# A change to a kernel

A Trainium2 kernel in raw Bass. Each change is traced through the code before it is run; then its result is given, and at the end why.

## The inputs

From the reference program:

~~~python
kernel_name = 'mk_gnn_preln_d2_gnn_r32_9e51b2'
~~~

The reference program's inputs, by name, type and shape:

~~~text
x: float32 [3125, 256]
src: int32 [53125]
dst: int32 [53125]
edge_attr_64: float32 [53125, 64]
edge_weight: float32 [53125]
L0_gnn_W_in: float32 [256, 256]
L0_gnn_b_in: float32 [256]
L0_gnn_W1: float32 [3, 256, 256]
L0_gnn_b1: float32 [3, 256]
L0_gnn_g1: float32 [3, 256]
L0_gnn_be1: float32 [3, 256]
L0_gnn_W2: float32 [3, 256, 256]
L0_gnn_b2: float32 [3, 256]
L0_gnn_g_out: float32 [3, 256]
L0_gnn_b_out: float32 [3, 256]
L1_gnn_eps: float32 []
L1_gnn_ee_w1: float32 [64, 256]
L1_gnn_ee_b1: float32 [256]
L1_gnn_ee_w2: float32 [256, 256]
L1_gnn_ee_b2: float32 [256]
L1_gnn_w1: float32 [256, 1024]
L1_gnn_b1: float32 [1024]
L1_gnn_g1: float32 [1024]
L1_gnn_be1: float32 [1024]
L1_gnn_w2: float32 [1024, 1024]
L1_gnn_b2: float32 [1024]
L1_gnn_g2: float32 [1024]
L1_gnn_be2: float32 [1024]
L1_gnn_w3: float32 [1024, 256]
L1_gnn_b3: float32 [256]
L1_gnn_bn_g: float32 [256]
L1_gnn_bn_b: float32 [256]
~~~

## The kernel

This version passes the check below. Parts that the changes do not touch are left out, as marked.

~~~python
from contextlib import ExitStack
import concourse.bass as bass
from concourse import mybir
F32 = mybir.dt.float32
BF16 = mybir.dt.bfloat16
I32 = mybir.dt.int32
ALU = mybir.AluOpType
ACT = mybir.ActivationFunctionType
AX = mybir.AxisListType
ds = bass.ds
P = 128
N = 3125
D = 256
DH = D // P
NB = -(-N // P)
NP = NB * P
LASTR = N - (NB - 1) * P
E = 53125
EP = 125
ET = E // EP
CH = 4
TC = -(-ET // CH)
ETP = CH * TC
NBP = NB + 1
EA = 64
KC = 4
KR = -(-(-(-E // P)) // KC)
KT = KC * KR
assert (KT - 1) * P < E <= KT * P
WIN = NP - P
H = 5
EB = 4
Q = 4
RING = Q * H
HOT = 2 * H
NT = -(-(E + NB * (P - 1)) // P)
NT = -(-NT // RING) * RING
NI = NT // RING
assert KT <= NT - RING
SC = 17
SCA = 9
STEPS = ET // SC
G = 5
NG = NB // G
GC = G * P
HC = GC // 2
L = 3
HID = 1024
KH = HID // P
EPS = 1e-5
assert EP * ET == E and ET % SC == 0 and NB == G * NG
def build(nc, t, out):
    with ExitStack() as ctx:
        def sb(name, shape, dt=F32):
            return ctx.enter_context(nc.sbuf_tensor(name, shape, dt))
        def ps(name, shape, dt=F32):
            return ctx.enter_context(nc.psum_tensor(name, shape, dt))
        def sem(name):
            return ctx.enter_context(nc.semaphore(name))
        table = nc.dram_tensor("table", [NP, D], F32, kind="Internal").ap()
        h1_rows = nc.dram_tensor("h1_rows", [NP, D], F32, kind="Internal").ap()
        rec1_d = nc.dram_tensor("rec1_d", [P * NT, 4], F32, kind="Internal").ap()
        rec2_d = nc.dram_tensor("rec2_d", [P * NT, EA], F32, kind="Internal").ap()
        rec3_d = nc.dram_tensor("rec3_d", [P * NT, 4], F32, kind="Internal").ap()
        e2_d = nc.dram_tensor("e2_d", [P, DH * NP], F32, kind="Internal").ap()
        accT = sb("accT", [P, 4, NP])
        x_nm = sb("x_nm", [P, NB, D])
        rec1 = sb("rec1", [P, NT, 4])
        work = sb("work", [P, RING * D + HOT * P + DH * GC])
        ring = work[:, 0:RING * D].rearrange("p (j f) -> p j f", f=D)
        hot = work[:, RING * D:RING * D + HOT * P].rearrange("p (j f) -> p j f", f=P)
        stT = work[:, RING * D + HOT * P:].rearrange("p (m c) -> p m c", m=DH)
        stF = work[:, RING * D + HOT * P:]
        stR = stF.rearrange("p (b f) -> p b f", f=D)
        mlp = work[:, 0:4 * HID]
        stN = sb("stN", [P, G, D])
        W_in = sb("W_in", [P, DH, D])
        W1 = sb("W1", [P, L, DH, D])
        W2 = sb("W2", [P, L, DH, D])
        ee2 = sb("ee2", [P, DH, D])
        ee1 = sb("ee1", [EA + 1, D])
# ... lines 82 to 86 left out
        def carve(parts, cols, dt=F32):
            w = cols if dt != BF16 else -(-cols // 2)
            a = region[0:parts, cur[0]:cur[0] + w]
            cur[0] += w
            assert cur[0] <= region.shape[1]
            return a if dt == F32 else a.bitcast(dt)
        cur2 = [0]
        def carve2(parts, cols, dt=F32):
            w = cols if dt != BF16 else -(-cols // 2)
            a = ring[:, :, :].rearrange("p j f -> p (j f)")[0:parts, cur2[0]:cur2[0] + w]
            cur2[0] += w
            assert cur2[0] <= RING * D
            return a if dt == F32 else a.bitcast(dt)
        OH = carve(EP, NBP * ETP, BF16).rearrange("p (b t) -> p b t", b=NBP)
# ... lines 101 to 116 left out
        U = carve2(TC, CH * ETP, BF16).rearrange("p (c t) -> p c t", c=CH)
# ... lines 118 to 122 left out
        cnt = sb("cnt", [EP, NBP])
# ... lines 124 to 136 left out
        first = sb("first", [KR, KC])
# ... lines 138 to 142 left out
        ident = sb("ident", [P, P])
# ... lines 144 to 159 left out
        LATE = {"L1_gnn_b1": (flat1, 0, HID), "L1_gnn_b3": (flat1, HID, D), "L1_gnn_bn_g": (flat1, HID + D, D),
                "L1_gnn_b2": (flat2, 0, HID), "L1_gnn_bn_b": (flat2, HID, D)}
        COLS = [("L0_gnn_b_in", 1)] + [(f"L0_gnn_{n}", L) for n in ("b1", "g1", "be1", "b2", "g_out", "b_out")] + \
# ... lines 163 to 168 left out
        for n, (flat, o, k) in LATE.items():
# ... lines 170 to 183 left out
        ymv = sb("ymv", [P, 2])
        ysd = sb("ysd", [P, 1])
        yrs = sb("yrs", [P, 1])
        ynb = sb("ynb", [P, 1])
        bank = [ps(f"bank{i}", [P, 512]) for i in range(8)]
        names = """ rows_in rows_done rows_turned flag_done rec2_in e2_out e2_in dve_g e_hot e_mm e_acc gscat_a gscat_b keys_done edges_in x_in fills filled1 filled2 w_in vec_in scat_a scat_b rec1_in
            stN_done tab_done ln_act m_h1 agg_mm m_y agg_summed e_summed m_out m_st consts rec1_copied hots_done pos_sum
            pos_done rec2_copied idx_done dve_c acc_done cnt_done totb_done pad_done
            starts_done ended_done blk_done sort_pe_r sort_dve_r ln_dve tr_done ev_T self_done
            hot_done ev_done bn_stat bn_sd bn_dve init_done mm_done m_mm1 m_mm2 m_z1 m_z2 m_sd1
            m_sd2 m_rs1 m_rs2 m_n1 m_n2 m_mm3 m_sdy late_in aT_done emb_done sort_pe_t
            sort_act_t stT_free st_done app_done wl1_in tr2_done r_done m_blk m_nz1
            m_nz2 m_t1 m_t2 m_a1 m_a2 attr_a attr_b g0 g1 g2 g3 ch0 ch1 ch2 ch3""".split()
        S = {n: sem(n) for n in names}
        block = ctx.enter_context(nc.Block())
        AG = 4
        CR = RING
        AC = H
        YC = 9
        def first_linear_of(l):
            return 1 + 2 * l + (l > 0)
        SUMS = 3
        def dram_T(ap, k):
            return ap.rearrange("(k p) n -> p k n", p=P)
        def tiles_in_order(eng, body):
            with eng.Fori(0, NI - 2) as i:
                body(i, False)
            flag = eng.value_load(general[0:1, 0:1], min_val=0, max_val=1)
            with eng.If(flag):
                with eng.Fori(NI - 2, NI - 1) as i:
                    body(i, False)
                body(NI - 1, True)
            with eng.Else():
                body(NI - 2, True)
        def skewed(eng, parts):
            lead, lag = max(k for k, _ in parts), -min(k for k, _ in parts)
            def step(i):
                for shift, part in parts:
                    if not isinstance(i, int) or 0 <= i + shift < NB:
                        part(i + shift)
            for i in range(-lead, lag):
                step(i)
            with eng.Fori(lag, NB - lead) as i:
                step(i)
            for i in range(NB - lead, NB + lag):
                step(i)
        @block.sync
        def _(sp):
            v = lambda n: t[n].rearrange("(p t) -> p t", p=EP)
            sp.wait_ge(S["keys_done"], 1)
            sp.dma_start(srci[:, 0:ET], v("src")).then_inc(S["edges_in"], 16)
            sp.dma_start(dsti[:, 0:ET], v("dst")).then_inc(S["edges_in"], 16)
            sp.dma_start(wgt[:, 0:ET], v("edge_weight")).then_inc(S["edges_in"], 16)
            sp.dma_start(x_nm[:, 0:NB - 1, :], t["x"][0:(NB - 1) * P, :].rearrange("(b p) f -> p b f", p=P)
                         ).then_inc(S["x_in"], 16)
            sp.dma_start(x_nm[0:LASTR, NB - 1, :], t["x"][(NB - 1) * P:N, :]).then_inc(S["x_in"], 16)
            sp.dma_start(nxt[0:EP - 1, 0:ET], t["dst"][1:1 + (EP - 1) * ET].rearrange("(p t) -> p t", t=ET)
                         ).then_inc(S["rows_in"], 16)
# ... lines 242 to 275 left out
            def store_rows(u):
                with sp.Fori(0, NG) as g:
                    sp.wait_ge(S["stN_done"], NG * u + 1 + g)
                    sp.dma_start(tv[:, ds(g * G, G), :], stN[:, :, :]).then_inc(S["tab_done"], 16)
# ... lines 280 to 312 left out
                def load(i, q):
                    sp.wait_ge(S["e_mm"], H * q + H + i * RING)
                    sp.dma_start(chunk[:, q, :, 0:EA], gv[:, ds(i * Q + q, 1), :, :].rearrange("p a j f -> p (a j) f")
                                 ).then_inc(S[f"ch{q}"], 16)
# ... lines 317 to 349 left out
            def mlp_rows(b, last):
                sp.wait_ge(S["m_y"], YC - 6 + b * 8)
                sp.wait_ge(S["agg_summed"], 1)
                sp.dma_start(h1b, h1_rows[ds(b * P, P), :]).then_inc(S["m_h1"], 16)
                sp.wait_ge(S["m_out"], b + 1)
                if last:
                    sp.dma_start(out[b * P:N, :], y[0:LASTR, :]).then_inc(S["m_st"], 16)
                else:
                    sp.dma_start(out[ds(b * P, P), :], y).then_inc(S["m_st"], 16)
# ... lines 359 to 363 left out
        def _(pool):
            k = [0]
            def c(ins):
                k[0] += 1
                ins.then_inc(S["consts"], 1)
                pool.wait_ge(S["consts"], k[0])
# ... lines 370 to 386 left out
            def scatter(rec, rd, h, done):
                for j in range(*halves[h]):
                    pool.indirect_dma_start(rd[:, :], bass.IndirectOffsetOnAxis(ap=rr1[:, j, 3:4].bitcast(I32), axis=0),
                                            rec[:, j, :], None).then_inc(S[done + "ab"[h]], 16)
# ... lines 391 to 428 left out
            for a in range(AG):
                pool.wait_ge(S["tab_done"], 16 * NG * (a + 1) + 16)
                def gathers(i):
                    for q in range(Q):
                        pool.wait_ge(S["agg_mm"], NT * a + H * q + H + i * RING)
                        idx = (rec1 if a < AG - 1 else rec2)[:, ds(i * RING + q * H, H), 0]
                        pool.nop(nofuse=True)
                        pool.tensor_copy(gidx[:, q * H:q * H + H], idx.bitcast(I32)).then_inc(S["idx_done"], 1)
                        pool.wait_ge(S["idx_done"], NI * Q * a + q + 1 + i * Q)
                        pool.nop(nofuse=True)
                        for j in range(q * H, q * H + H):
                            pool.indirect_dma_start(ring[:, j, :], None, table[:, :],
                                                    bass.IndirectOffsetOnAxis(ap=gidx[:, j:j + 1], axis=0)
                                                    ).then_inc(S[f"g{q}"], 16)
# ... lines 443 to 448 left out
        def _(dve):
            k = {"dve_c": 0, "dve_g": 0}
            def link(ins, name):
                k[name] += 1
                ins.then_inc(S[name], 1)
                dve.wait_ge(S[name], k[name])
# ... lines 455 to 457 left out
            dve.sem_inc(S["m_y"], YC)
            dve.sem_inc(S["m_st"], 16)
            dve.sem_inc(S["tab_done"], 16)
# ... lines 461 to 476 left out
            dve.wait_ge(S["edges_in"], 48)
            dve.wait_ge(S["consts"], 11)
            def sort(s, arr, other, chain):
                c = lambda ins: link(ins, chain)
                m = meta[s]
                c(dve.tensor_scalar(keyi, arr, 7, None, ALU.arith_shift_right))
                c(dve.tensor_copy(keyf, keyi))
                c(dve.memset(keyf[:, ET:ETP], -1.0))
                if s:
                    dve.wait_ge(S["cnt_done"], NBP)
                for b in range(NBP):
                    dve.tensor_scalar(OH[:, b, :], keyf, float(b), None, ALU.is_equal).then_inc(S["hots_done"], 1)
                c(dve.tensor_scalar(low, arr, P - 1, None, ALU.bitwise_and))
                c(dve.tensor_copy(m[:, :, 1], low))
                c(dve.tensor_copy(m[:, :, 0].bitcast(I32), other))
                c(dve.tensor_copy(m[:, :, 2], wgt))
                dve.wait_ge(S["totb_done"], s + 1)
                c(dve.tensor_copy(padi[:, :], bank[0][0:NBP, 0:P]))
                c(dve.tensor_scalar(padi[:, :], padi[:, :], P - 1, None, ALU.add))
                c(dve.tensor_scalar(padi[:, :], padi[:, :], 7, None, ALU.arith_shift_right))
                dve.tensor_scalar(padf[:, :], padi[:, :], float(P), None, ALU.mult).then_inc(S["pad_done"], 1)
                dve.wait_ge(S["starts_done"], s + 1)
                c(dve.tensor_copy(start[:, :], bank[1][:, 0:NBP]))
                c(dve.tensor_copy(end[:, :], bank[2][0:NBP, 0:1]))
                dve.tensor_scalar(ended, blk128, end[:, 0:1], None, ALU.is_ge).then_inc(S["ended_done"], 1)
                c(dve.memset(posf, 0.0))
                for b in range(NBP + 1):
                    if b < NBP:
                        dve.wait_ge(S["sort_pe_r"], NBP * s + b + 1)
                        if b >= 2:
                            dve.wait_ge(S["pos_sum"], NBP * s + b - 1)
                        dve.scalar_tensor_tensor(term[b % 2], bank[6 + b % 2][0:EP, 0:ETP], start[0:EP, b:b + 1],
                                                 OH[:, b, :], ALU.add, ALU.mult).then_inc(S["sort_dve_r"], 1)
                    if b:
                        dve.wait_ge(S["sort_dve_r"], NBP * s + b)
                        if b > 1:
                            dve.wait_ge(S["pos_sum"], NBP * s + b - 1)
                        dve.tensor_tensor(posf, posf, term[(b - 1) % 2], ALU.add).then_inc(S["pos_sum"], 1)
                dve.wait_ge(S["pos_sum"], NBP * (s + 1))
                c(dve.tensor_copy(keyi, posf))
                c(dve.tensor_scalar(low, keyi, P - 1, None, ALU.bitwise_and))
                c(dve.tensor_scalar(keyi, keyi, 7, None, ALU.arith_shift_right))
                dve.scalar_tensor_tensor(m[:, :, 3].bitcast(I32), low, float(NT), keyi, ALU.mult, ALU.add
                                         ).then_inc(S["pos_done"], 1)
                dve.wait_ge(S["blk_done"], s + 1)
                c(dve.tensor_scalar(blkoff[s][:, :], bank[3][0:1, 0:NT], float(NB - 1), float(P), ALU.min, ALU.mult))
                dve.wait_ge(S["pos_done"], s + 1)
# ... lines 524 to 547 left out
            def group_stats(r, g):
                for j in range(G):
                    dve.bn_stats(st[:, ds(g * G + j, 1), :], x_nm[:, ds(g * G + j, 1), :]).then_inc(S["ln_dve"], 1)
            def row_scales(r):
                dve.wait_ge(S["ln_dve"], (2 * r + 1) * NB + r)
                for b in range(NB):
                    dve.bn_aggr(mv[:, b, :], st[:, b, :]).then_inc(S["ln_dve"], 1)
                dve.wait_ge(S["ln_act"], r * (NB + 1) + 1)
                c(dve.reciprocal(rs[:, :], sd[:, :]))
                dve.scalar_tensor_tensor(nb[:, :], mv[:, :, 0], -1.0, rs[:, :], ALU.mult, ALU.mult
                                         ).then_inc(S["ln_dve"], 1)
# ... lines 559 to 583 left out
                                dve.sem_inc(S["stN_done"], 1)
                        else:
                            xs = x_nm[:, ds(g * G + 2 * q, n), :]
                            dve.tensor_tensor(xs, xs, src, ALU.add).then_inc(S["ev_T"], 1)
# ... lines 588 to 597 left out
                def one_hot(i, j):
                    q = j // H
                    if j % H == 0:
                        dve.wait_ge(S[mm], t0 + (q + 1) * H - HOT + CR + i * RING)
                    if first_layer:
                        r = rec1[:, ds(i * RING + j, 1), :]
                        ins = dve.tensor_scalar(hot[:, j % HOT, :], iota[:, :], r[:, 0, 1:2], r[:, 0, 2:3],
                                                ALU.is_equal, ALU.mult)
                    else:
                        ins = dve.tensor_scalar(hot[:, j % HOT, :], iota[:, :], rec2[:, ds(i * RING + j, 1), 1], None,
                                                ALU.is_equal)
                    ins.then_inc(S[hots], 1)
                def first_columns(i, j):
                    return nc.values_load_multi_w_load_instructions(
                        offsets[0:1, ds(i * RING + j, H)], engines=[mybir.EngineType.DVE],
                        min_val=0, max_val=WIN)[1]
                def add(i, j, off):
                    dve.wait_ge(S[mm], t0 + CR + j + 1 + i * RING)
                    dve.wait_ge(S[acc], t0 + granted + j + i * RING)
                    tgt = accT[:, row:row + 2, ds(off, P)]
                    dve.tensor_tensor(tgt, tgt, bank[banks[j % len(banks)]][:, 0:D].rearrange("p (w n) -> p w n", w=2),
                                      ALU.add).then_inc(S[acc], 1)
                for j in range(H):
                    one_hot(0, j)
                def ring_of_adds(i, last):
                    for j in range(RING):
                        if not last or j + H < RING:
                            one_hot(i + (j + H) // RING, (j + H) % RING)
                        if j % H == 0:
                            offs = first_columns(i, j)
                        add(i, j, offs[j % H])
                    if last:
                        dve.wait_ge(S[acc], t0 + granted + RING + i * RING)
# ... lines 631 to 636 left out
                    dve.sem_inc(S["e_summed" if edges else "agg_summed"], 1)
# ... lines 638 to 676 left out
            with dve.Fori(0, NG) as g:
                for j in range(G):
# ... lines 679 to 681 left out
                    dve.tensor_tensor(stN[:, j, :], stF[:, j * D:j * D + D],
                                      rows["L1_gnn_ee_b2"][:, :], ALU.add).then_inc(S["init_done"], 1)
                dve.wait_ge(S["init_done"], G + g * G)
                dve.sem_inc(S["stN_done"], 1)
                for m in range(DH):
                    for hh in range(2):
                        n = 3 if hh == 0 else 2
                        dve.wait_ge(S["tr_done"], 4 * NG + 3 * NG * AG + m * 2 + hh + 1 + g * 4)
                        cols = ds(g * GC + hh * 3 * P, n * P)
                        dve.scalar_tensor_tensor(accT[:, m, cols], bank[4 + m * 2 + hh][:, 0:n * P], eps2[:, 0:1],
                                                 accT[:, 2 + m, cols], ALU.mult, ALU.add).then_inc(S["ev_T"], 1)
                dve.wait_ge(S["ev_T"], 4 * NG + 3 * NG * AG + 4 + g * 4)
                dve.sem_inc(S["self_done"], 1)
            accumulate(AG - 1)
# ... lines 696 to 713 left out
            def mlp_result(b):
                dve.wait_ge(S["m_mm3"], 1 + b)
                dve.wait_ge(S["m_st"], 16 + b * 16)
                dve.tensor_tensor(y, bank[6][:, 0:D], rows["L1_gnn_b3"], ALU.add).then_inc(S["m_y"], 1)
                dve.wait_ge(S["m_h1"], 16 * NG + 16 + b * 16)
                dve.wait_ge(S["m_y"], YC + 1 + b * 8)
                dve.tensor_tensor(y, y, h1b, ALU.add).then_inc(S["m_y"], 1)
                dve.wait_ge(S["m_y"], YC + 2 + b * 8)
                dve.bn_stats(yst[:, :], y).then_inc(S["m_y"], 1)
                dve.wait_ge(S["m_y"], YC + 3 + b * 8)
                dve.nop(nofuse=True)
                dve.bn_aggr(ymv[:, :], yst[:, :]).then_inc(S["m_y"], 1)
                dve.wait_ge(S["m_sdy"], 1 + b)
                dve.reciprocal(yrs[:, :], ysd[:, :]).then_inc(S["m_y"], 1)
                dve.wait_ge(S["m_y"], YC + 5 + b * 8)
                dve.tensor_scalar(y, y, ymv[:, 0:1], yrs[:, 0:1], ALU.subtract, ALU.mult).then_inc(S["m_y"], 1)
                dve.wait_ge(S["m_y"], YC + 6 + b * 8)
                dve.tensor_tensor(y, y, rows["L1_gnn_bn_g"], ALU.mult).then_inc(S["m_y"], 1)
                dve.wait_ge(S["m_y"], YC + 7 + b * 8)
                dve.tensor_tensor(y, y, rows["L1_gnn_bn_b"][:, :], ALU.add).then_inc(S["m_y"], 1)
                dve.wait_ge(S["m_y"], YC + 8 + b * 8)
                dve.scalar_tensor_tensor(y, y, 0.0, x_nm[:, ds(b, 1), :].rearrange("p a f -> p (a f)"), ALU.max,
                                         ALU.add).then_inc(S["m_out"], 1)
            dve.wait_ge(S["late_in"], 16 * len(LATE))
            skewed(dve, ((1, lambda b: mlp_norm(0, b)), (-2, mlp_result), (0, lambda b: mlp_norm(1, b))))
        @block.scalar
        def _(act):
            act.sem_inc(S["ev_done"], 4)
            act.sem_inc(S["aT_done"], 2)
            act.sem_inc(S["emb_done"], 2)
            def sort(s):
                for b in range(NBP):
                    act.wait_ge(S["hots_done"], NBP * s + b + 1)
                    if b:
                        act.wait_ge(S["cnt_done"], NBP * s + b)
                    elif s:
                        act.wait_ge(S["totb_done"], 1)
                    act.activation(junk, OH[:, b, :], ACT.Identity, accum_out=cnt[:, b:b + 1]
                                   ).then_inc(S["cnt_done"], 1)
                with act.Fori(0, NBP // 2) as i:
                    for r in range(2):
                        act.wait_ge(S["sort_pe_t"], NBP * s + r + 1 + i * 2)
                        act.copy(tot[:, r, :, :].rearrange("p c m -> p (c m)"), bank[4 + r][0:TC, 0:CH * EP]
                                 ).then_inc(S["sort_act_t"], 1)
# ... lines 758 to 760 left out
            with act.If(flag):
                sort(1)
            def ln_rows(r):
                act.wait_ge(S["ln_dve"], 2 * NB * (r + 1) + r)
                act.activation(sd[:, :], mv[:, :, 1], ACT.Sqrt, bias=epsc[:, 0:1]).then_inc(S["ln_act"], 1)
                act.wait_ge(S["ln_dve"], (2 * NB + 1) * (r + 1))
                flat = stF
                with act.Fori(0, NG) as g:
                    for j in range(G):
                        if j == 0:
                            act.wait_ge(S["stT_free"], (AG * NG + NG) * r + 1 + g)
                        act.activation(flat[:, j * D:j * D + D], x_nm[:, ds(g * G + j, 1), :], ACT.Relu,
                                       bias=nb[:, ds(g * G + j, 1)], scale=rs[:, ds(g * G + j, 1)]
                                       ).then_inc(S["ln_act"], 1)
            def evacuate(d, buf, name, l):
                with act.Fori(0, NG) as g:
                    for m in range(DH):
                        for hh in range(2):
                            q = m * 2 + hh
                            act.wait_ge(S["mm_done"], 4 * NG * d + q + 1 + g * 4)
                            act.activation(accT[:, buf + m, ds(g * GC + hh * HC, HC)], bank[q][:, 0:HC], ACT.Identity,
                                           bias=vec[name][:, l * DH + m:l * DH + m + 1]).then_inc(S["ev_done"], 1)
            def to_stage(u):
                with act.Fori(0, NG) as g:
                    act.wait_ge(S["stT_free"], NG + NG * u + 1 + g)
                    act.nop(nofuse=True)
                    for m in range(DH):
                        src = accT[:, m, ds(g * GC, GC)]
                        if u:
                            act.activation(stT[:, m, :], src, ACT.Relu, bias=bbi[:, m:m + 1], scale=bsc[:, m:m + 1]
                                           ).then_inc(S["st_done"], 1)
                        else:
                            act.copy(stT[:, m, :], src).then_inc(S["st_done"], 1)
                    act.wait_ge(S["st_done"], 2 * NG * u + 2 + g * 2)
                    if 0 < u < L:
                        act.nop(nofuse=True)
                        for m in range(DH):
                            act.copy(accT[:, m, ds(g * GC, GC)], stT[:, m, :]).then_inc(S["app_done"], 1)
                        act.wait_ge(S["app_done"], 4 * NG * u - 2 * NG + 2 + g * 2)
                    act.sem_inc(S["self_done"], 1)
            def bn_sd(d):
                act.wait_ge(S["bn_stat"], (4 * NG + 2) * (d + 1))
                act.activation(bsd[:, :], bmv[:, :, 1], ACT.Sqrt, bias=epsc[:, 0:1]).then_inc(S["bn_sd"], 1)
            act.wait_ge(S["consts"], 11)
            act.wait_ge(S["x_in"], 32)
            ln_rows(0)
# ... lines 807 to 810 left out
            def copy_turned(i, j):
                act.wait_ge(S["tr2_done"], j + 1 + i * RING)
                act.wait_ge(S["r_done"], j + 1 + i * RING)
                act.copy(aT[:, j % 2, :], bank[2 + j % 2][0:EA + 1, 0:P]).then_inc(S["aT_done"], 1)
            def embed(i, j):
                act.wait_ge(S["r_done"], 2 + j + 1 + i * RING)
                act.wait_ge(S["e_mm"], CR - EB + j + 1 + i * RING)
                act.activation(emb[:, j % EB, :], bank[4 + j % 2][:, 0:D], ACT.Relu).then_inc(S["emb_done"], 1)
            copy_turned(0, 0)
            def ring_of_embeddings(i, last):
                for j in range(RING):
                    if not last or j + 1 < RING:
                        copy_turned(i + (j + 1) // RING, (j + 1) % RING)
                    embed(i, j)
# ... lines 825 to 847 left out
            ln_rows(1)
            act.wait_ge(S["acc_done"], AC + NT * (AG - 1))
            for n in LATE:
                act.dma_start(rows[n], t[n].partition_broadcast(P)).then_inc(S["late_in"], 16)
            pieces = [(w1, "L1_gnn_w1", k) for k in range(DH)] + [(w2, "L1_gnn_w2", k) for k in range(KH)] + \
                     [(w3, "L1_gnn_w3", slice(0, KH))]
            for i, (dest, n, k) in enumerate(pieces):
                act.wait_ge(S["acc_done"], AC + NT * (AG - 1) + (i + 1) * RING)
                act.dma_start(dest[:, k], dram_T(t[n], dest.shape[1])[:, k]).then_inc(S["wl1_in"], 16)
            def block_columns(b):
                if not isinstance(b, int) or b:
                    act.wait_ge(S["m_mm1"], b)
                act.nop(nofuse=True)
                for m in range(DH):
                    act.copy(hblk[:, m, :], accT[:, m, ds(b * P, P)]).then_inc(S["m_blk"], 1)
            def normalise(s, b):
                act.wait_ge(S[("m_z1", "m_z2")[s]], 5 + b * 5)
                act.activation(msd[s][:, :], mmv[s][:, 1:2], ACT.Sqrt, bias=epsc[:, 0:1]
                               ).then_inc(S[("m_sd1", "m_sd2")[s]], 1)
                act.wait_ge(S[("m_n1", "m_n2")[s]], 1 + b)
                act.activation(z[s], z[s], ACT.Identity, bias=mnb[s][:, 0:1], scale=mrs[s][:, 0:1]
                               ).then_inc(S[("m_nz1", "m_nz2")[s]], 1)
            def turned(s, b):
                for kk in range(KH):
                    act.wait_ge(S[("m_t1", "m_t2")[s]], kk // 4 + 1 + b * 2)
                    act.activation(zT[s][:, kk, :], bank[2 + kk // 4][:, kk % 4 * P:kk % 4 * P + P], ACT.Relu,
                                   bias=mvec[("L1_gnn_be1", "L1_gnn_be2")[s]][:, kk:kk + 1],
                                   scale=mvec[("L1_gnn_g1", "L1_gnn_g2")[s]][:, kk:kk + 1]
                                   ).then_inc(S[("m_a1", "m_a2")[s]], 1)
            def result_deviation(b):
                act.wait_ge(S["m_y"], YC + 4 + b * 8)
                act.activation(ysd[:, :], ymv[:, 1:2], ACT.Sqrt, bias=epsc[:, 0:1]).then_inc(S["m_sdy"], 1)
            act.wait_ge(S["agg_summed"], 1)
            skewed(act, ((1, lambda b: normalise(0, b)), (2, block_columns), (-1, lambda b: turned(1, b)),
                         (-2, result_deviation), (1, lambda b: turned(0, b)), (0, lambda b: normalise(1, b))))
        @block.tensor
        def _(pe):
            pe.sem_inc(S["agg_mm"], CR)
            pe.sem_inc(S["e_mm"], CR)
            pe.sem_inc(S["stT_free"], 1)
            pe.sem_inc(S["r_done"], 2)
            pe.wait_ge(S["consts"], 11)
            def sort(s):
                pe.wait_ge(S["cnt_done"], NBP * (s + 1))
                pe.matmul(bank[0][0:NBP, 0:P], cnt[:, :], onesf[0:EP, :], start=True, stop=True).then_inc(S["totb_done"], 1)
                def column_sums(b, r, first=False):
                    if not first:
                        pe.wait_ge(S["sort_act_t"], NBP * s + b - 1)
                    for c in range(CH):
                        ins = pe.matmul(bank[4 + r][0:TC, c * EP:(c + 1) * EP], OH[:, ds(b, 1), c * TC:(c + 1) * TC]
                                        .rearrange("p a t -> p (a t)"), onesb, start=True, stop=True)
                    ins.then_inc(S["sort_pe_t"], 1)
                def ranks(b, r, first=False):
                    if not first:
                        pe.wait_ge(S["sort_dve_r"], NBP * s + b - 1)
                    pe.matmul(bank[6 + r][0:EP, 0:ETP], Lm, OH[:, ds(b, 1), :], start=True, stop=False)
                    pe.wait_ge(S["sort_act_t"], NBP * s + b + 1)
                    for c in range(CH):
                        ins = pe.matmul(bank[6 + r][0:EP, 0:ETP], tot[:, r, c, :], U[:, c, :], start=False,
                                        stop=c == CH - 1)
                    ins.then_inc(S["sort_pe_r"], 1)
                if s:
                    pe.wait_ge(S["pos_done"], 1)
                column_sums(0, 0, True)
                column_sums(1, 1, True)
                pe.wait_ge(S["pad_done"], s + 1)
                pe.matmul(bank[1][:, 0:NBP], padf[:, :], U25[:, :], start=True, stop=True)
                pe.matmul(bank[2][0:NBP, 0:1], V25[:, :], padf[:, 0:1], start=True, stop=True).then_inc(S["starts_done"], 1)
                ranks(0, 0, True)
                pe.wait_ge(S["ended_done"], s + 1)
                pe.matmul(bank[3][0:1, 0:NT], onesf[0:NBP, 0:1], ended, start=True, stop=True).then_inc(S["blk_done"], 1)
                column_sums(2, 0)
                ranks(1, 1, True)
                column_sums(3, 1)
                with pe.Fori(1, NBP // 2 - 1) as i:
                    for r in range(2):
                        ranks(i * 2 + r, r)
                        column_sums(i * 2 + 2 + r, r)
                for b in (NBP - 2, NBP - 1):
                    ranks(b, b % 2)
                pe.wait_ge(S["sort_dve_r"], NBP * (s + 1))
# ... lines 929 to 934 left out
            pe.matmul(bank[3][0:1, 0:KC + 1], onesf[:, 0:1], bad[:, :], start=True, stop=True
                      ).then_inc(S["rows_turned"], 1)
            pe.wait_ge(S["flag_done"], 1)
            flag = pe.value_load(general[0:1, 0:1], min_val=0, max_val=1)
            with pe.If(flag):
                sort(1)
            def rows_to_columns(base_tr, base_ln, base_ev, first):
                flat = stF
                with pe.Fori(0, NG) as g:
                    pe.wait_ge(S["ln_act"], base_ln + G + g * G)
                    if not first:
                        pe.wait_ge(S["ev_T"], base_ev + g * 4)
                    for m in range(DH):
                        for hh in range(2):
                            n = 3 if hh == 0 else 2
                            for j in range(n):
                                jj = hh * 3 + j
                                ins = pe.transpose(bank[4 + m * 2 + hh][:, j * P:j * P + P],
                                                   flat[:, jj * D + m * P:jj * D + m * P + P], ident[:, :])
                            ins.then_inc(S["tr_done"], 1)
                    if first:
                        pe.wait_ge(S["ev_T"], 4 + g * 4)
                    else:
                        pe.wait_ge(S["m_h1"], 16 + g * 16)
                        pe.wait_ge(S["init_done"], G + g * G)
                    pe.wait_ge(S["tr_done"], base_tr + 4 + g * 4)
                    pe.sem_inc(S["stT_free"], 1)
            def linear(d, lhs, buf, ready=None):
                with pe.Fori(0, NG) as g:
                    if ready:
                        pe.wait_ge(S[ready[0]], ready[1] + g * ready[2])
                    for m in range(DH):
                        for hh in range(2):
                            q = m * 2 + hh
                            pe.wait_ge(S["ev_done"], 4 * NG * d + q + 1 + g * 4)
                            for kk in range(DH):
                                ins = pe.matmul(bank[q][:, 0:HC], lhs[:, kk, m * P:m * P + P],
                                                accT[:, buf + kk, ds(g * GC + hh * HC, HC)], start=kk == 0,
                                                stop=kk == DH - 1)
                            ins.then_inc(S["mm_done"], 1)
            def columns_to_rows(u):
                with pe.Fori(0, NG) as g:
                    pe.wait_ge(S["st_done"], 2 * NG * u + 2 + g * 2)
                    pe.wait_ge(S["ev_T"], 4 * NG + 3 * NG * u + g * 3)
                    for q in range(3):
                        for j in range(2 * q, min(2 * q + 2, G)):
                            for m in range(DH):
                                o = (j - 2 * q) * D + m * P
                                ins = pe.transpose(bank[4 + q][:, o:o + P], stT[:, m, j * P:j * P + P], ident[:, :])
                        ins.then_inc(S["tr_done"], 1)
                    pe.wait_ge(S["tr_done"], 4 * NG + 3 * NG * u + 3 + g * 3)
                    if 0 < u < L:
                        pe.wait_ge(S["app_done"], 4 * NG * u - 2 * NG + 2 + g * 2)
                    pe.sem_inc(S["stT_free"], 1)
            def one_hot_products(a):
                def ring_of_products(i, last=False):
                    for j in range(RING):
                        if j % H == 0:
                            pe.wait_ge(S[f"g{j // H}"], 16 * H * (NI * a + 1) + i * (16 * H))
                        pe.wait_ge(S["hot_done"], NT * a + j + 1 + i * RING)
                        pe.wait_ge(S["acc_done"], NT * a + j - H + 1 + AC + i * RING)
                        for w in range(DH):
                            ins = pe.matmul(bank[j % H][:, w * P:w * P + P], ring[:, j, w * P:w * P + P],
                                            hot[:, j % HOT, :], start=True, stop=True)
                        ins.then_inc(S["agg_mm"], 1)
                if a < AG - 1:
                    with pe.Fori(0, NI) as i:
                        ring_of_products(i)
                else:
                    tiles_in_order(pe, ring_of_products)
            def edge_embeddings():
                def turn_attributes(i, j):
                    if j % H == 0:
                        pe.wait_ge(S[f"ch{j // H}"], 16 + i * 16)
                    pe.wait_ge(S["aT_done"], j + 1 + i * RING)
                    pe.transpose(bank[2 + j % 2][0:EA + 1, 0:P], chunk[:, j // H, j % H, :],
                                 ident[:, :]).then_inc(S["tr2_done"], 1)
                def first_linear(i, j):
                    pe.wait_ge(S["aT_done"], 2 + j + 1 + i * RING)
                    pe.wait_ge(S["emb_done"], j + 1 + i * RING)
                    pe.matmul(bank[4 + j % 2][:, 0:D], aT[:, j % 2, :], ee1[:, :], start=True, stop=True
                              ).then_inc(S["r_done"], 1)
                def products(i, j):
                    pe.wait_ge(S["e_hot"], j + 1 + i * RING)
                    pe.wait_ge(S["e_acc"], j + 1 + i * RING)
                    pe.wait_ge(S["emb_done"], 2 + j + 1 + i * RING)
                    for w in range(DH):
                        ins = pe.matmul(bank[(0, 1, 6, 7)[j % EB]][:, w * P:w * P + P], emb[:, j % EB, w * P:w * P + P],
                                        hot[:, j % HOT, :], start=True, stop=True)
                    ins.then_inc(S["e_mm"], 1)
                def ring_of_products(i, last):
                    for j in range(RING):
                        for ahead, part in ((2, turn_attributes), (1, first_linear), (0, products)):
                            if not last or j + ahead < RING:
                                part(i + (j + ahead) // RING, (j + ahead) % RING)
                turn_attributes(0, 0)
                turn_attributes(0, 1)
                first_linear(0, 0)
                tiles_in_order(pe, ring_of_products)
            rows_to_columns(0, 1, 0, True)
            pe.wait_ge(S["w_in"], 16 * (1 + 2 * L + 3))
            linear(0, W_in, 2)
            columns_to_rows(0)
            pe.wait_ge(S["ev_T"], 4 * NG + 3 * NG)
            edge_embeddings()
            pe.wait_ge(S["e_summed"], 1)
            for l in range(L):
                one_hot_products(l)
                pe.wait_ge(S["acc_done"], NT * (l + 1) + AC)
                linear(first_linear_of(l), W1[:, l, :, :], 0)
                linear(first_linear_of(l) + 1, W2[:, l, :, :], 2, ("app_done", 4 * NG * l + 2, 2))
                columns_to_rows(l + 1)
                if l == 0:
                    pe.wait_ge(S["e2_in"], 16)
                    linear(SUMS, ee2, 2)
                    pe.wait_ge(S["ev_done"], 4 + 4 * NG * (SUMS + 1))
            rows_to_columns(4 * NG + 3 * NG * AG, NB + 2, 4 * NG + 3 * NG * AG, False)
            pe.wait_ge(S["ev_T"], 8 * NG + 3 * NG * AG)
            one_hot_products(AG - 1)
            pe.wait_ge(S["wl1_in"], 16 * (DH + KH + 1))
            def first_map(b):
                pe.wait_ge(S["m_blk"], 2 + b * 2)
                for q in range(2):
                    for kk in range(DH):
                        ins = pe.matmul(bank[q][:, :], hblk[:, kk, :], w1[:, kk, q * 512:q * 512 + 512],
                                        start=kk == 0, stop=kk == DH - 1)
                ins.then_inc(S["m_mm1"], 1)
            def turn(s, b):
                pe.wait_ge(S[("m_nz1", "m_nz2")[s]], 1 + b)
                if s == 0 and (not isinstance(b, int) or b >= 2):
                    pe.wait_ge(S["m_a2"], b * KH - KH)
                if s == 1 and (not isinstance(b, int) or b < NB - 1):
                    pe.wait_ge(S["m_a1"], b * KH + 2 * KH)
                for kk in range(KH):
                    ins = pe.transpose(bank[2 + kk // 4][:, kk % 4 * P:kk % 4 * P + P], z[s][:, kk * P:kk * P + P],
                                       ident[:, :])
                    if kk % 4 == 3:
                        ins.then_inc(S[("m_t1", "m_t2")[s]], 1)
            def second_map(b):
                for q in range(2):
                    for kk in range(KH):
                        pe.wait_ge(S["m_a1"], kk + 1 + b * KH)
                        ins = pe.matmul(bank[4 + q][:, :], zT[0][:, kk, :], w2[:, kk, q * 512:q * 512 + 512],
                                        start=kk == 0, stop=kk == KH - 1)
                ins.then_inc(S["m_mm2"], 1)
            def third_map(b):
                pe.wait_ge(S["m_y"], YC - 7 + b * 8)
                for kk in range(KH):
                    pe.wait_ge(S["m_a2"], kk + 1 + b * KH)
                    ins = pe.matmul(bank[6][:, 0:D], zT[1][:, kk, :], w3[:, kk, :], start=kk == 0, stop=kk == KH - 1)
                ins.then_inc(S["m_mm3"], 1)
            skewed(pe, ((1, first_map), (-2, third_map), (-1, lambda b: turn(1, b)), (0, second_map),
                        (1, lambda b: turn(0, b))))
_INS = ['x', 'src', 'dst', 'edge_attr_64', 'edge_weight', 'L0_gnn_W_in', 'L0_gnn_b_in', 'L0_gnn_W1', 'L0_gnn_b1',
# ... lines 1089 to 1092 left out
def kernel(**inputs):
# ... lines 1094 to 1098 left out
    for name in _INS:
# ... lines 1100 to 1103 left out
        tensors[name] = nc.dram_tensor(f"in_{name}", a.shape, mybir.dt.from_np(a.dtype), kind="ExternalInput").ap()
    out = nc.dram_tensor("out_0", (N, D), F32, kind="ExternalOutput").ap()
# ... lines 1106 to 1109 left out
~~~

## The check

Each version is built for the chip and then run in the instruction-level simulator with its race detector on. The run must end, and the outputs must be finite and agree with the reference within bounds. A version can fail by a data race, a semaphore race, a deadlock, NaN or inf, wrong values, a read of memory that it has not written, or a refusal by the build. The simulator fills memory that was never written with NaN and refuses most reads of bytes that still belong to an earlier tile.

## Change 1, to the kernel above

~~~diff
--- before.py
+++ after.py
@@ -22,6 +22,7 @@
 TC = -(-ET // CH)
 ETP = CH * TC
 NBP = NB + 1
+KA = 18
 EA = 64
 KC = 4
 KR = -(-(-(-E // P)) // KC)
@@ -72,6 +73,9 @@
         stT = work[:, RING * D + HOT * P:].rearrange("p (m c) -> p m c", m=DH)
         stF = work[:, RING * D + HOT * P:]
         stR = stF.rearrange("p (b f) -> p b f", f=D)
+        assert NB * D <= RING * D + HOT * P
+        all_rows = work[:, 0:NB * D]
+        all_cols = all_rows.rearrange("p (m n) -> p m n", m=DH)
         mlp = work[:, 0:4 * HID]
         stN = sb("stN", [P, G, D])
         W_in = sb("W_in", [P, DH, D])
@@ -187,7 +191,7 @@
         ynb = sb("ynb", [P, 1])
         bank = [ps(f"bank{i}", [P, 512]) for i in range(8)]
         names = """ rows_in rows_done rows_turned flag_done rec2_in e2_out e2_in dve_g e_hot e_mm e_acc gscat_a gscat_b keys_done edges_in x_in fills filled1 filled2 w_in vec_in scat_a scat_b rec1_in
-            stN_done tab_done ln_act m_h1 agg_mm m_y agg_summed e_summed m_out m_st consts rec1_copied hots_done pos_sum
+            stN_done tab_done ln_act m_h1 agg_mm m_y agg_summed e_summed m_out m_st consts rec1_copied hots_done cnt_rest pos_sum
             pos_done rec2_copied idx_done dve_c acc_done cnt_done totb_done pad_done
             starts_done ended_done blk_done sort_pe_r sort_dve_r ln_dve tr_done ev_T self_done
             hot_done ev_done bn_stat bn_sd bn_dve init_done mm_done m_mm1 m_mm2 m_z1 m_z2 m_sd1
@@ -483,13 +487,15 @@
                 c(dve.tensor_copy(keyf, keyi))
                 c(dve.memset(keyf[:, ET:ETP], -1.0))
                 if s:
-                    dve.wait_ge(S["cnt_done"], NBP)
+                    dve.wait_ge(S["cnt_done"], KA)
                 for b in range(NBP):
                     dve.tensor_scalar(OH[:, b, :], keyf, float(b), None, ALU.is_equal).then_inc(S["hots_done"], 1)
                 c(dve.tensor_scalar(low, arr, P - 1, None, ALU.bitwise_and))
                 c(dve.tensor_copy(m[:, :, 1], low))
                 c(dve.tensor_copy(m[:, :, 0].bitcast(I32), other))
                 c(dve.tensor_copy(m[:, :, 2], wgt))
+                dve.wait_ge(S["hots_done"], NBP * (s + 1))
+                dve.tensor_reduce(cnt[:, KA:NBP], OH[:, KA:NBP, 0:ET], AX.X, ALU.add).then_inc(S["cnt_rest"], 1)
                 dve.wait_ge(S["totb_done"], s + 1)
                 c(dve.tensor_copy(padi[:, :], bank[0][0:NBP, 0:P]))
                 c(dve.tensor_scalar(padi[:, :], padi[:, :], P - 1, None, ALU.add))
@@ -742,10 +748,10 @@
             act.sem_inc(S["aT_done"], 2)
             act.sem_inc(S["emb_done"], 2)
             def sort(s):
-                for b in range(NBP):
+                for b in range(KA):
                     act.wait_ge(S["hots_done"], NBP * s + b + 1)
                     if b:
-                        act.wait_ge(S["cnt_done"], NBP * s + b)
+                        act.wait_ge(S["cnt_done"], KA * s + b)
                     elif s:
                         act.wait_ge(S["totb_done"], 1)
                     act.activation(junk, OH[:, b, :], ACT.Identity, accum_out=cnt[:, b:b + 1]
@@ -764,12 +770,11 @@
                 act.wait_ge(S["ln_dve"], 2 * NB * (r + 1) + r)
                 act.activation(sd[:, :], mv[:, :, 1], ACT.Sqrt, bias=epsc[:, 0:1]).then_inc(S["ln_act"], 1)
                 act.wait_ge(S["ln_dve"], (2 * NB + 1) * (r + 1))
-                flat = stF
                 with act.Fori(0, NG) as g:
                     for j in range(G):
-                        if j == 0:
-                            act.wait_ge(S["stT_free"], (AG * NG + NG) * r + 1 + g)
-                        act.activation(flat[:, j * D:j * D + D], x_nm[:, ds(g * G + j, 1), :], ACT.Relu,
+                        if r and j == 0:
+                            act.wait_ge(S["stT_free"], AG * NG + 1 + g)
+                        act.activation(stF[:, j * D:j * D + D] if r else all_rows[:, ds(g * GC * DH + j * D, D)], x_nm[:, ds(g * G + j, 1), :], ACT.Relu,
                                        bias=nb[:, ds(g * G + j, 1)], scale=rs[:, ds(g * G + j, 1)]
                                        ).then_inc(S["ln_act"], 1)
             def evacuate(d, buf, name, l):
@@ -782,15 +787,16 @@
                                            bias=vec[name][:, l * DH + m:l * DH + m + 1]).then_inc(S["ev_done"], 1)
             def to_stage(u):
                 with act.Fori(0, NG) as g:
-                    act.wait_ge(S["stT_free"], NG + NG * u + 1 + g)
-                    act.nop(nofuse=True)
+                    if u:
+                        act.wait_ge(S["stT_free"], NG * u + 1 + g)
+                        act.nop(nofuse=True)
                     for m in range(DH):
                         src = accT[:, m, ds(g * GC, GC)]
                         if u:
                             act.activation(stT[:, m, :], src, ACT.Relu, bias=bbi[:, m:m + 1], scale=bsc[:, m:m + 1]
                                            ).then_inc(S["st_done"], 1)
                         else:
-                            act.copy(stT[:, m, :], src).then_inc(S["st_done"], 1)
+                            act.copy(all_cols[:, m, ds(g * GC, GC)], src).then_inc(S["st_done"], 1)
                     act.wait_ge(S["st_done"], 2 * NG * u + 2 + g * 2)
                     if 0 < u < L:
                         act.nop(nofuse=True)
@@ -884,11 +890,12 @@
         def _(pe):
             pe.sem_inc(S["agg_mm"], CR)
             pe.sem_inc(S["e_mm"], CR)
-            pe.sem_inc(S["stT_free"], 1)
+            pe.sem_inc(S["stT_free"], NG + 1)
             pe.sem_inc(S["r_done"], 2)
             pe.wait_ge(S["consts"], 11)
             def sort(s):
-                pe.wait_ge(S["cnt_done"], NBP * (s + 1))
+                pe.wait_ge(S["cnt_done"], KA * (s + 1))
+                pe.wait_ge(S["cnt_rest"], s + 1)
                 pe.matmul(bank[0][0:NBP, 0:P], cnt[:, :], onesf[0:EP, :], start=True, stop=True).then_inc(S["totb_done"], 1)
                 def column_sums(b, r, first=False):
                     if not first:
@@ -938,26 +945,37 @@
             flag = pe.value_load(general[0:1, 0:1], min_val=0, max_val=1)
             with pe.If(flag):
                 sort(1)
-            def rows_to_columns(base_tr, base_ln, base_ev, first):
-                flat = stF
-                with pe.Fori(0, NG) as g:
-                    pe.wait_ge(S["ln_act"], base_ln + G + g * G)
-                    if not first:
-                        pe.wait_ge(S["ev_T"], base_ev + g * 4)
+            def turn_rows(rows5, m, hh):
+                for j in range(3 - hh):
+                    jj = hh * 3 + j
+                    ins = pe.transpose(bank[4 + m * 2 + hh][:, j * P:j * P + P],
+                                       rows5[:, jj * D + m * P:jj * D + m * P + P], ident[:, :])
+                ins.then_inc(S["tr_done"], 1)
+            def turn_columns(cols5, q):
+                for j in range(2 * q, min(2 * q + 2, G)):
+                    for m in range(DH):
+                        o = (j - 2 * q) * D + m * P
+                        ins = pe.transpose(bank[4 + q][:, o:o + P], cols5[:, m, j * P:j * P + P], ident[:, :])
+                ins.then_inc(S["tr_done"], 1)
+            def first_rows_to_columns():
+                for g in range(NG):
+                    pe.wait_ge(S["ln_act"], 1 + G + g * G)
                     for m in range(DH):
                         for hh in range(2):
-                            n = 3 if hh == 0 else 2
-                            for j in range(n):
-                                jj = hh * 3 + j
-                                ins = pe.transpose(bank[4 + m * 2 + hh][:, j * P:j * P + P],
-                                                   flat[:, jj * D + m * P:jj * D + m * P + P], ident[:, :])
-                            ins.then_inc(S["tr_done"], 1)
-                    if first:
-                        pe.wait_ge(S["ev_T"], 4 + g * 4)
-                    else:
-                        pe.wait_ge(S["m_h1"], 16 + g * 16)
-                        pe.wait_ge(S["init_done"], G + g * G)
-                    pe.wait_ge(S["tr_done"], base_tr + 4 + g * 4)
+                            if g:
+                                pe.wait_ge(S["ev_T"], g * 4 - 4 + m * 2 + hh + 1)
+                            turn_rows(all_rows[:, g * G * D:(g + 1) * G * D], m, hh)
+            def last_rows_to_columns():
+                base = 4 * NG + 3 * NG * AG
+                with pe.Fori(0, NG) as g:
+                    pe.wait_ge(S["ln_act"], NB + 2 + G + g * G)
+                    pe.wait_ge(S["ev_T"], base + g * 4)
+                    for m in range(DH):
+                        for hh in range(2):
+                            turn_rows(stF, m, hh)
+                    pe.wait_ge(S["m_h1"], 16 + g * 16)
+                    pe.wait_ge(S["init_done"], G + g * G)
+                    pe.wait_ge(S["tr_done"], base + 4 + g * 4)
                     pe.sem_inc(S["stT_free"], 1)
             def linear(d, lhs, buf, ready=None):
                 with pe.Fori(0, NG) as g:
@@ -972,18 +990,20 @@
                                                 accT[:, buf + kk, ds(g * GC + hh * HC, HC)], start=kk == 0,
                                                 stop=kk == DH - 1)
                             ins.then_inc(S["mm_done"], 1)
+            def first_columns_to_rows():
+                for g in range(NG):
+                    pe.wait_ge(S["st_done"], 2 + g * 2)
+                    for q in range(3):
+                        pe.wait_ge(S["ev_T"], 4 * NG + (g * 3 - 3 + q + 1 if g else 0))
+                        turn_columns(all_cols[:, :, g * GC:(g + 1) * GC], q)
             def columns_to_rows(u):
                 with pe.Fori(0, NG) as g:
                     pe.wait_ge(S["st_done"], 2 * NG * u + 2 + g * 2)
                     pe.wait_ge(S["ev_T"], 4 * NG + 3 * NG * u + g * 3)
                     for q in range(3):
-                        for j in range(2 * q, min(2 * q + 2, G)):
-                            for m in range(DH):
-                                o = (j - 2 * q) * D + m * P
-                                ins = pe.transpose(bank[4 + q][:, o:o + P], stT[:, m, j * P:j * P + P], ident[:, :])
-                        ins.then_inc(S["tr_done"], 1)
+                        turn_columns(stT, q)
                     pe.wait_ge(S["tr_done"], 4 * NG + 3 * NG * u + 3 + g * 3)
-                    if 0 < u < L:
+                    if u < L:
                         pe.wait_ge(S["app_done"], 4 * NG * u - 2 * NG + 2 + g * 2)
                     pe.sem_inc(S["stT_free"], 1)
             def one_hot_products(a):
@@ -1031,10 +1051,10 @@
                 turn_attributes(0, 1)
                 first_linear(0, 0)
                 tiles_in_order(pe, ring_of_products)
-            rows_to_columns(0, 1, 0, True)
+            first_rows_to_columns()
             pe.wait_ge(S["w_in"], 16 * (1 + 2 * L + 3))
-            linear(0, W_in, 2)
-            columns_to_rows(0)
+            linear(0, W_in, 2, ("ev_T", 4, 4))
+            first_columns_to_rows()
             pe.wait_ge(S["ev_T"], 4 * NG + 3 * NG)
             edge_embeddings()
             pe.wait_ge(S["e_summed"], 1)
@@ -1048,7 +1068,7 @@
                     pe.wait_ge(S["e2_in"], 16)
                     linear(SUMS, ee2, 2)
                     pe.wait_ge(S["ev_done"], 4 + 4 * NG * (SUMS + 1))
-            rows_to_columns(4 * NG + 3 * NG * AG, NB + 2, 4 * NG + 3 * NG * AG, False)
+            last_rows_to_columns()
             pe.wait_ge(S["ev_T"], 8 * NG + 3 * NG * AG)
             one_hot_products(AG - 1)
             pe.wait_ge(S["wl1_in"], 16 * (DH + KH + 1))
~~~

### Trace

**1. The diff in order.**
- KA = 18 is added.
- `all_rows` and `all_cols` are new views of `work[:, 0:6400]`.
- Semaphore `cnt_rest` is added.
- DVE sort: the `cnt_done` wait becomes KA, and a `tensor_reduce` fills `cnt[:, 18:26]`.
- ACT sort counts 18 blocks.
- `ln_rows(0)` writes `all_rows` with no `stT_free` wait; `r=1` waits on a new base.
- `to_stage(0)` writes `all_cols` with no wait; `u>=1` waits on a new base.
- PE: `stT_free` starts at NG+1, and the sort waits on KA and `cnt_rest`.
- `rows_to_columns` splits into first and last forms. `columns_to_rows(0)` becomes `first_columns_to_rows`. `linear(0)` gets a ready wait on `ev_T`.

**2. Sizes.** NB=25, NBP=26, ET=425, ETP=428, NG=G=5, D=256, GC=640. E+25·127=56300 gives 440 tiles, so NT=440 and NI=22. `work` is 20·256 + 10·128 + 1280 = 7680 columns. `NB*D` is 6400, equal to 5120+1280, so the assert holds exactly. `all_rows` covers ring and hot and ends where `stF` begins. No allocation grows. The largest index in `ds(g * GC * DH + j * D, D)` is 5120+1024+256=6400, in bounds. `all_cols` at m=1, g=4 ends at 3200+3200=6400.

**3. Split counting.** Does every column of `cnt` get written before the matmul? ACT writes columns 0..17, DVE writes 18..25. PE waits `cnt_done >= 18*(s+1)` and `cnt_rest >= s+1`, covering both writers. DVE waits `hots_done >= 26*(s+1)` before the reduce, so its own OH writes have landed. The input is bf16 zeros and ones and the output is fp32; VectorE computes in fp32 and a count of at most 425 is exact. Columns 425..427 are left out, and `memset(keyf[:, ET:ETP], -1.0)` makes them zero for ACT too. Both operands are in SBUF on EP partitions, the reduction along the free axis: legal. Whether the positional order `AX.X, ALU.add` matches the builder cannot be seen, but `AX` was already imported.

**4. Second sort.** ACT at s=1, b=1 waits 18+1=19, and the 18 increments of s=0 plus its own first give 19. At b=17 it waits 35. The total of 36 meets PE's wait. DVE rewrites OH after `cnt_done >= 18`, which covers all ACT reads; its own reduce precedes the `totb_done` wait, since PE needs `cnt_rest` first. PE reads of OH are closed by `sort_pe_r` up to 26. DVE overwriting `cnt[:, 18:]` at s=1 follows `totb_done >= 1` from its own s=0 pass. ACT at s=1, b=0 waits `totb_done >= 1`. A deadlock? The reduce stands before DVE's `totb_done` wait, so no cycle forms.

**5. `stT_free`.** It starts at 6. `to_stage(1)` g=0 waits 5+1=6, met; g=1 waits 7, given by `columns_to_rows(1)` g=0. u=2 g=0 waits 11=6+5. u=3 g=0 waits 16. After u=3 the value is 21. `ln_rows(1)` g=0 waits 20+1=21, g=1 waits 22, given by `last_rows_to_columns` g=0. All five groups work out. With the old base the numbers were 11 and 26, each lower by five now because ten increments became five at the start. `if u < L` with u>=1 equals the old condition.

**6. First transposes.** Bank 4+q at group g waits `ev_T >= 4(g-1)+q+1`. g=1, q=0 waits 1; g=4, q=3 waits 16. DVE's evacuation order lies in left-out lines; the four increments per group in q order match the printed final pass. `ln_act` waits 6, 11, ..., 26, against one Sqrt plus 25 rows. The removed `tr_done` wait only guarded reuse of the single stage, which this pass no longer reuses. `tr_done` still totals 20.

**7. `linear(0)`.** The old function ended with `ev_T >= 20`. Now group g waits 4+4g: 4, 12 at g=2, 20 at g=4. Group g reads only columns of group g, written by those four evacuations. Banks 0..3 are disjoint from 4..7.

**8. `to_stage(0)` over `all_rows`.** Can ACT overwrite rows that PE still transposes? The call site of `evacuate(0)` is in unprinted lines, but `to_stage(0)` copies `accT` rows 0 and 1, which it produces, from `mm_done`. The last `mm_done` follows `ev_T >= 20`, so all 20 transposes have been evacuated and their reads are over. The Trainium skill also states that matmuls complete in program order. The removed `stT_free` wait at g=0 was satisfied before `linear` started, so it never ordered `accT` either.

**9. Second turn.** g=0 waits `ev_T >= 20`; g=1, q=0 waits 21; g=4, q=2 waits 20+12-3+3=32. Each frees exactly bank 4+q of the earlier group. `st_done` goes 2, 4, ..., 10. Total `tr_done` is 35, as later bases expect.

**10. Later users of ring and hot.** Hot: DVE's first one-hots belong to the edge accumulation, whose products PE issues only after `ev_T >= 35`. DVE must therefore have finished evacuating first, hence all `all_cols` reads are done. Ring: Pool gathers after `tab_done >= 16*5+16=96`, the sixteen initial plus all five stores, each following DVE's evacuation of transposed rows.

**11. Earlier users of ring.** `U = carve2(...)` lies in `ring`, 856 words, and PE reads it in `ranks`. ACT now writes those bytes in `ln_rows(0)`. Is it ordered? ACT first waits `ln_dve >= 50` and 51. `group_stats` and `row_scales` are defined after `sort`, and DVE's sort waits for `sort_pe_r` of every block, up to 26(s+1), so U's last read precedes, provided the sort calls stand before the statistics; these call sites are not printed. ACT itself passes through `If(flag): sort(1)` first. Other carve2 tenants may stand in unprinted lines, and any scatter reading from there would need its own wait; that cannot be decided here.

**12. Weighing.** Every printed count closes: 18+8 columns, 6/11/16/21 for `stT_free`, per-bank `ev_T` waits, and the move to `all_rows`. No fault is certain. The riskiest new access is ACT's write of `all_rows` over `U` and other ring scratch, closed for U by `act.wait_ge(S["ln_dve"], 2 * NB * (r + 1) + r)` behind DVE's sort. Should something fail, a data race on ring scratch is the likeliest form. The forecast is a pass.

Verdict before the run: it passes the check (chance of passing: 70 in 100).

### Result

The version passed the check.

## Why change 1 passed

A near version failed with a data race:

~~~text
RaceCondition: Single-core race (core 0)
READ(accT) without proper synchronization with prior op WRITE(accT) which is DVE instruction #201, but this READ is only synchronized with DVE instructions through #200.
Prior Instruction I-2352 : DVE TensorCopy out=[dt.float32@accT_set:R[DVE_tmp_2359][[12800, 128], [1, 384]]] in=[dt.float32@bank4_set:[[512, 128], [1, 384]]]  update:S[ev_T]++1
Current Instruction I-12766 :  PE Matmult out=[dt.float32@bank0_set:[[512, 128], [1, 320]]] in=[dt.float32@accT_set:R[PE_tmp_12764][[12800, 128], [1, 320]], dt.float32@W_in_set:[[512, 128], [1, 128]]] start_tensor_calc=True stop_tensor_calc=False tile_size=(128, 128) tile_position=(0, 0) 
~~~

From that version to this one:

~~~diff
--- before.py
+++ after.py
@@ -1054,5 +1054,5 @@
             first_rows_to_columns()
             pe.wait_ge(S["w_in"], 16 * (1 + 2 * L + 3))
-            linear(0, W_in, 2)
+            linear(0, W_in, 2, ("ev_T", 4, 4))
             first_columns_to_rows()
             pe.wait_ge(S["ev_T"], 4 * NG + 3 * NG)
~~~

The change drops PE's per-group wait `pe.wait_ge(S["ev_T"], 4 + g * 4)`, which on its last trip had held PE until all 20 evacuations had landed. In `first_rows_to_columns` the remaining `ev_T` waits only free a bank. The last is `g * 4 - 4 + m * 2 + hh + 1` at g=4, m=1, hh=1, which is 16. Evacuations 17 to 20, the whole of group 4, are then unordered with PE's reads of `accT` in `linear`.

`linear(0, W_in, 2, ("ev_T", 4, 4))` restores the order. Group g waits for 4+4g, so group 0 waits for 4 and group 4 for 20, and each group reads only its own 640 columns.

The near version lacked that argument and failed. The message has a PE Matmult of `accT` with `W_in_set` into bank0, synchronized with DVE only through #200. DVE #201 is the copy of 384 columns from bank4, with `S[ev_T]++1`. Bank4 with 384 columns is m=0, hh=0. So #201 is likely the 17th evacuation and #200 the 16th, which matches the last wait.

The message gives the deciding rule: a read of what another engine wrote must be synchronized with that write, here by a wait reaching DVE #201. The Trainium skill's overview agrees that engines run in parallel and only semaphores order them. Whether the fault shows on a chip: not run.

The trace in hindsight. Step 7 decided it: it recounted 4, 12 and 20 against group g's own columns, and step 6 had put the last bank wait at 16. Step 12 named the write over `U` as riskiest, while the near version broke at step 7's place.

Step 10 gives the wrong ground for "DVE must therefore have finished evacuating first"; the pass does not show the conclusion itself false. PE's `ev_T` wait of 35 holds back the products, not the one-hot writes. `one_hot(0, 0)` needs only `t0` + 5 - 10 + 20 = `t0` + 15, and `e_mm` starts at 20, so with `t0` zero (a left-out value) it passes at once. DVE's own order, in left-out lines, must protect `hot`.

Steps 3, 6, 8 and 11 rested partly on left-out lines. The pass settles, for this run, the operand order of the reduce and the ring scratch doubt.

To carry over. When a per-group wait is removed to let a pass run ahead, recount the highest value its remaining bank-reuse waits reach, and check that the next reader of the evacuated buffer waits for the last group's evacuations too.
